# A change to a kernel

A Trainium2 kernel in raw Bass. Each change is traced through the code before it is run; then its result is given, and at the end why.

## The inputs

From the reference program:

~~~python
kernel_name = 'mk_adaln_d1_jaxref_r8_69dcf3'
~~~

The reference program's inputs, by name, type and shape:

~~~text
L0_attn_x: float32 [8, 512, 128]
L0_attn_Wq: float32 [128, 128]
L0_attn_Wk: float32 [128, 128]
L0_attn_Wv: float32 [128, 128]
L0_attn_Wo: float32 [128, 128]
L0_attn_Wg1: float32 [128, 8]
L0_attn_Wg2: float32 [8, 128]
L0_attn_ln_w: float32 [128]
L0_attn_ln_b: float32 [128]
L0_ffn_ln1_w: float32 [128]
L0_ffn_ln1_b: float32 [128]
L0_ffn_w_qkv: float32 [128, 384]
L0_ffn_w_proj: float32 [128, 128]
L0_ffn_ln2_w: float32 [128]
L0_ffn_ln2_b: float32 [128]
L0_ffn_gate_w: float32 [128, 8]
L0_ffn_gate_b: float32 [8]
L0_ffn_w1: float32 [8, 128, 512]
L0_ffn_w2: float32 [8, 512, 128]
L0_c: float32 [8, 128]
L0_wmod: float32 [128, 768]
~~~

## The kernel

This version passes the check below. Parts that the changes do not touch are left out, as marked.

~~~python
from contextlib import ExitStack
import numpy as np
import concourse.bass as bass
from concourse import mybir
F32 = mybir.dt.float32
F32R = mybir.dt.float32r
U32 = mybir.dt.uint32
ALU = mybir.AluOpType
ACT = mybir.ActivationFunctionType
AX = mybir.AxisListType.X
P = 128
HEADS = 16
HD = P // HEADS
E = 8
LN_X, LN_ATTN, LN_X1, LN_H = range(4)
LNS = 4
DVE_STEPS = 72
LAG_S2 = 16 + 8
LAG_PV = 12
EXP_RING = 4
SHIFT = 18
Y_AT = LAG_S2 + LAG_PV + 17
P_AT, PROJ_AT, LN2_AT, T2_AT, LOGITS_AT, ROUTE_AT, COUNT_AT = 2, 5, 10, 18, 20, 22, 29
VALUES_AT = 8
CARRY_AT = 28
LN_SLOTS = 4
CHUNK_AT, UNIT_AT, ATTEND_AT = (86, 1, 9, 20), (0, 1, 2, 4, 6), 8
LN_ATTN_AT, T_ATTN_AT, OUT_AT, X1_AT, LN_X1_AT, LN_H_AT, T_H_AT = 31, 37, 39, 40, 42, 50, 56
KEY_AT = (58, 59, 66, 67, 74, 75, 88, 89)
LN_X_AT, T_X_AT, QKV_AT, GATE_AT, ROPE_AT, T_QK_AT = 58, 65, (67, 68, 70, 71), 72, 74, 80
END = 1000
UNITS = 19
class Stage:
    def __init__(self, steps):
        self.steps, self.at = steps, 0
    def go_on(self, slot):
        while self.at <= slot:
            self.at = next(self.steps, END)
def is_row(row, n):
    return isinstance(row, int) and row == n
EPS = 1e-5
HG = 4
HJ = HEADS // HG
QR = 32
TILES = 32
REGION = (TILES + 1) * P
SLOT_TILES = TILES + E
RING = 8
Z, RESIDUAL, GATE, TOKEN = slice(0, P), slice(P, 2 * P), slice(2 * P, 3 * P), slice(3 * P, 3 * P + 1)
SLOT = 3 * P + 1
TABLE = {}
# ... lines 52 to 58 left out
TABLE_COLS = _at
# ... lines 60 to 88 left out
def build(nc, a, out, scratch, slots):
    B, S, D = a["x"].shape
    NT = S // P
    HID = a["w1"].shape[2]
    HT = HID // P
    NQ = HG * HJ * NT
    SCALE = float(1.0 / np.sqrt(HD))
    assert D == P and S == 512 and HT == 4 and NT == 4 and B * NT == TILES and SLOT_TILES % RING == 0
    with ExitStack() as ctx:
        def sb(name, shape, dt=F32):
            return ctx.enter_context(nc.sbuf_tensor(name, shape, dt))
        def sem(name):
            return ctx.enter_context(nc.semaphore(name))
        table = sb("table", [P, TABLE_COLS])
        def const(name):
            s, n = TABLE[name]
            return table[:, s:s + n]
# ... lines 106 to 162 left out
        negmax = sb("negmax", [P, HG, HJ, NT])
# ... lines 164 to 168 left out
        logits = sb("logits", [P, NT, E])
        best = sb("best", [P, NT])
        onehot = sb("onehot", [P, NT, E])
# ... lines 172 to 206 left out
        bank = ctx.enter_context(nc.psum_tensor("bank", [P, 8, S], F32))
# ... lines 208 to 236 left out
        qT_ready = sem("qT_ready")
        kT_ready = sem("kT_ready")
# ... lines 239 to 243 left out
        gated = sem("gated")
# ... lines 245 to 251 left out
        parts_ready = sem("parts_ready")
        quads_ready = sem("quads_ready")
        max_mm = sem("max_mm")
        max_taken = sem("max_taken")
# ... lines 256 to 264 left out
        y_ready = sem("y_ready")
# ... lines 266 to 299 left out
        N_LOADS = 12
        SA, CA, GA, SB, CB, GB = range(6)
        PREPARED = 1 + 4 + 2 + 2 * HG
        SLOTS = NQ + LAG_S2 + LAG_PV
        KEYS_67 = 6
        def key_bank(r):
            return (6 if r < KEYS_67 else 0) + r % 2
        out_rows = out.rearrange("b s d -> (b s) d")
        block = ctx.enter_context(nc.Block())
        @block.sync
# ... lines 310 to 349 left out
            def softmax_row(i, has_before, has_inputs):
                for g in range(HG):
                    if g == 2 and has_before:
                        sp.wait_ge(scattered, 16 * NT * i)
                        load_gb(i)
                    if g == 2 and has_inputs:
                        next_x(i + 2)
                    if g == 3 and has_inputs:
                        next_mod(i + 2)
                    sp.wait_ge(shiftT_ready, i * HG + g + 1)
                    for j in range(HJ):
                        r = QR * j + 3 * HD
                        sp.dma_start(q_quads[r:r + 2, g, j, :].bitcast(F32),
                                     shiftT[2 * j:2 * j + 2, g % 2, :].bitcast(F32)).then_inc(shift_landed[g % 2], 16)
# ... lines 364 to 396 left out
        def _(pool):
# ... lines 398 to 404 left out
            def rsqrt(ready, done, count):
                pool.wait_ge(ready, count)
                nc.gpsimd.tensor_tensor(rstd[:, :], vareps[:, :], minus_half[:, :], ALU.pow).then_inc(done, 1)
            def query_blocks(row, c):
                if c < 2:
                    pool.wait_ge(qT_ready, row + 1)
                else:
                    pool.wait_ge(unit_mm, row * UNITS + 5 * (c - 1))
                nc.gpsimd.tensor_tensor(q_blocks[:, c % 2], qT[:, c * P:(c + 1) * P].unsqueeze(1)
                                        .broadcast_to([P, HEADS, P]),
                                        const("head_mask").unsqueeze(2).broadcast_to([P, HEADS, P]), ALU.mult)\
                    .then_inc(blocks_ready, 1)
# ... lines 417 to 428 left out
            def query_quads(row, g):
                pool.wait_ge(parts_ready, row * 2 * HG + 2 * g + 2)
                nc.gpsimd.tensor_tensor(q_quads[:, g], kq_parts[:, 2 * g + 1, :].bitcast(F32).unsqueeze(1)
                                        .broadcast_to([P, HJ, S]),
                                        const("quad_mask").unsqueeze(2).broadcast_to([P, HJ, S]), ALU.mult)\
                    .then_inc(quads_ready, 1)
            def cross(row):
# ... lines 436 to 440 left out
                for d0, d1 in ((0, hd2), (hd2, 0)):
                    nc.gpsimd.tensor_tensor(crosses[:, :, :, d0:d0 + hd2], heads[:, :, :, d1:d1 + hd2],
                                            sin[:, :, :, d0:d0 + hd2].broadcast_to([P, NT, 2 * HEADS, hd2]), ALU.mult)\
                        .then_inc(crossed, 1)
            def finish(row):
                pool.wait_ge(norm2_ready, row + 1)
                pool.wait_ge(gb_landed, 16 * row + 16)
                nc.gpsimd.tensor_tensor(rows[:, :, RESIDUAL], h_kept[:, :, :], rows[:, :, GATE], ALU.mult)\
                    .then_inc(kept_step, 1)
                pool.wait_ge(kept_step, row + 1)
                nc.gpsimd.tensor_tensor(rows[:, :, RESIDUAL], rows[:, :, RESIDUAL], x1_kept[:, :, :], ALU.add)\
                    .then_inc(kept, 1)
# ... lines 453 to 458 left out
                                            rows[:, t, :], None).then_inc(scattered, 16)
            def softmax_row(before, after, ahead):
                if after is not None:
                    query_blocks(after, 2)
                if before is not None:
                    rsqrt(var2_ready, rstd2_ready, before + 1)
                if after is not None:
                    query_blocks(after, 3)
                if before is not None:
                    finish(before)
                if after is not None:
# ... lines 470 to 483 left out
                if after is not None:
                    query_quads(after, 2)
                if ahead is not None:
                    query_blocks(ahead, 0)
                    query_blocks(ahead, 1)
                if after is not None:
                    query_quads(after, 3)
            rsqrt(var_ready, rstd_ready, 1)
            pool.wait_ge(loaded, 16 * N_LOADS)
            cross(0)
            query_blocks(0, 0)
            query_blocks(0, 1)
            softmax_row(None, 0, 1)
            softmax_row(None, 1, 2)
            with pool.Fori(1, B - 2) as i:
# ... lines 499 to 516 left out
        def _(act):
# ... lines 518 to 523 left out
            def inputs(row):
                yield T_X_AT + 1
                act.wait_ge(mod_landed, 32 * row + 32)
                copy_T(row, 0, pT, 0, mod_cols[:, 1:2], mod_cols[:, 0:1])
                for t in range(NT):
                    yield QKV_AT[t] + 1
                    act.wait_ge(qkv_mm, row * NT + t + 1)
                    nc.scalar.activation(tanh_qk[:, t, :], bank[:, t % 2, 0:2 * P], ACT.Tanh, scale=0.5)
                    nc.scalar.activation(v[:, t, :], bank[:, t % 2, 2 * P:3 * P], ACT.Identity)
                    nc.scalar.activation(v_heads[:, t].rearrange("p q (j n) -> p q j n", j=HJ)[:, :, :, 0:HD], bank[:, t % 2, 2 * P:3 * P].rearrange(
                        "p (q j d) -> p q j d", q=HG, d=HD), ACT.Identity).then_inc(tanh_ready, 1)
                yield GATE_AT + 1
                act.wait_ge(gate_mm, row + 1)
                nc.scalar.activation(tanh_gateT[:, :], bank[:, 0, :], ACT.Tanh, scale=0.5).then_inc(gate_ready, 1)
                yield T_QK_AT + 1
                act.wait_ge(q_transposed, row + 1)
                nc.scalar.activation(qT[:, :], bank[:, 0, :], ACT.Identity).then_inc(qT_ready, 1)
                yield T_QK_AT + 2
                act.wait_ge(k_transposed, row + 1)
                nc.scalar.activation(kT[:, :], bank[:, 1, :], ACT.Identity).then_inc(kT_ready, 1)
            def linear(row):
                yield T_ATTN_AT + 1
                copy_T(row, 1, pT, 7, ln_cols[:, 0:1], ln_cols[:, 1:2])
                yield T_H_AT + 1
                copy_T(row, 2, hT, 7, ln_cols[:, 2:3], ln_cols[:, 3:4])
            def keys(row):
                for r in range(2 * HG):
                    yield KEY_AT[r] + 1
                    act.wait_ge(qkproj_mm, row * 2 * HG + r + 1)
                    if r >= 2:
                        act.wait_ge(parts_ready, row * 2 * HG + r - 1)
                    sel = const(("k_sel", "q_sel")[r % 2])
                    nc.scalar.activation(rounded[:, r % 2, :], bank[:, key_bank(r), :], ACT.Identity,
                                         scale=sel[:, 0:1], bias=sel[:, 2:3]).then_inc(rounded_ready, 1)
            def values(row):
                yield VALUES_AT + 1
                act.wait_ge(vproj_mm, row + 1)
                nc.scalar.activation(vones[:, :, :, 0:HD],
                                     bank[:, 4, :].rearrange("p (t h d) -> p t h d", h=HEADS, d=HD),
                                     ACT.Identity).then_inc(vones_ready, 1)
            def finish(row):
                yield P_AT + 1
                act.wait_ge(p_transposed, row * 2 + 1)
                nc.scalar.activation(pT[:, :], bank[:, 4, :], ACT.Identity).then_inc(pT_ready, 1)
                yield T2_AT + 1
                act.wait_ge(p_transposed, row * 2 + 2)
                nc.scalar.activation(pT[:, :], bank[:, 4, :], ACT.Identity, scale=ln_cols[:, 4:5],
                                     bias=ln_cols[:, 5:6]).then_inc(pT_ready, 1)
            def carry(row, has_before):
                yield CARRY_AT
                if has_before:
# ... lines 575 to 577 left out
                nc.scalar.activation(x1_kept[:, :, :], x1[:, :, :], ACT.Identity).then_inc(carried, 1)
            def softmax_row(i, *stages):
                stages = [Stage(steps) for steps in stages]
                for s in range(SLOTS):
                    for stage in stages:
                        stage.go_on(s)
                    if i is None:
# ... lines 585 to 593 left out
                    if 0 <= m < NQ:
                        w, j = divmod(m, HJ)
                        act.wait_ge(s2_mm, i * NQ + m + 1)
                        if j == 0 and w >= EXP_RING:
                            act.wait_ge(pv_mm, i * HG * NT + w + 1 - EXP_RING)
# ... lines 599 to 632 left out
        def _(pe):
# ... lines 634 to 642 left out
            def tile(T, t):
                return T[:, t * P:(t + 1) * P]
            def transpose_tiles(b, src, signal):
                for t in range(NT):
                    last = nc.tensor.transpose(tile(bank[:, b, :], t), src(t), ident)
                last.then_inc(signal, 1)
            def unit(row, c, n):
                u = 5 * c + (n if c < NT - 1 or n == 0 else n - 1)
                if u >= 2:
                    pe.wait_ge(unit_taken, row * UNITS + u - 1)
                elif not is_row(row, 0):
                    pe.wait_ge(parts_ready, (row - 1) * 2 * HG + KEYS_67)
                if n == 1:
                    last = mm(bank[:, 6 + u % 2, 0:P], rot[:, c, P:2 * P], v[:, c, :], start=True, stop=True)
                else:
                    if n == 0:
                        pe.wait_ge(blocks_ready, row * NT + c + 1)
                    q = max(n - 1, 0)
                    last = mm(bank[:, 6 + u % 2, :].rearrange("p (h n) -> p h n", n=P), tile(kT, c),
                              q_blocks[:, c % 2].rearrange("p (q j) n -> p j q n", j=4)[:, q], start=True, stop=True)
                last.then_inc(unit_mm, 1)
            def attend(row, c, core):
                if c >= 1:
                    pe.wait_ge(gated, row * NT + c)
                elif is_row(row, 1):
                    pe.wait_ge(gated, NT)
                elif not is_row(row, 0):
                    pe.wait_ge(y_ready, (row - 2) * HG + HG - 1)
                if core is not None and c == NT - 1:
                    pe.wait_ge(shiftT_ready, core * HG + 1)
                if c >= 2:
                    pe.wait_ge(state_ready, row * (NT - 2) + c - 1)
                pe.wait_ge(unit_taken, row * UNITS + min(5 * (c + 1), UNITS))
                if c >= 1:
                    mm(bank[:, 5, 0:P], state[:, c - 1, :], tile(qT, c), start=True, stop=False,
                       skip_group_check=True)
                for n in range(4):
                    for q in range(HG):
                        last = mm(bank[QR * q:QR * (q + 1), 5, 0:P], v_heads[:, c, q, QR * n:QR * (n + 1)],
                                  scores_m[:, n, q, :],
                                  start=c == 0 and n == 0, stop=n == 3, skip_group_check=True)
                last.then_inc(attn_mm, 1)
            def chunk(row, c, core):
                for n in range(5):
                    if n != 1 or c < NT - 1:
                        yield CHUNK_AT[c] + UNIT_AT[n]
                        if c == n == 0:
                            pe.wait_ge(kT_ready, row + 1)
                        unit(row, c, n)
                yield CHUNK_AT[c] + ATTEND_AT
                attend(row, c, core)
            def inputs(row, core):
                yield T_X_AT
                pe.wait_ge(norm_ready, row * LNS + LN_X + 1)
                if core is not None:
                    pe.wait_ge(max_taken, core * NQ + NQ)
                elif row:
                    pe.wait_ge(kT_ready, row)
                transpose_tiles(0, lambda t: norm[:, t, :], transposed)
                for t in range(NT):
                    yield QKV_AT[t]
                    if t == 0:
                        pe.wait_ge(hT_ready, row * 3 + 1)
                    if t >= 2:
                        pe.wait_ge(silu_ready, row * NT + t - 1)
                    mm(bank[:, t % 2, 0:3 * P], tile(pT, t), attn_w[:, 0:3 * P], start=True, stop=True)\
                        .then_inc(qkv_mm, 1)
                yield GATE_AT
                pe.wait_ge(silu_ready, row * NT + NT - 1)
                mm(bank[:, 0, :], attn_w[:, 3 * P:4 * P], pT[:, :], start=True, stop=True).then_inc(gate_mm, 1)
                yield T_QK_AT
                pe.wait_ge(rot_ready, row + 1)
                pe.wait_ge(gate_ready, row + 1)
                transpose_tiles(0, lambda t: rot[:, t, 0:P], q_transposed)
                yield T_QK_AT + 1
                transpose_tiles(1, lambda t: rot[:, t, P:2 * P], k_transposed)
                yield from chunk(row, 0, None)
            def linear(row, core):
                for c in range(1, NT):
                    yield from chunk(row, c, core)
                yield LN_ATTN_AT - 1
                pe.wait_ge(gated, row * NT + NT)
                transpose_tiles(6, lambda t: tile(attnT, t), attn_transposed)
                yield T_ATTN_AT
                pe.wait_ge(norm_ready, row * LNS + LN_ATTN + 1)
                transpose_tiles(7, lambda t: norm[:, t, :], transposed)
                yield OUT_AT
                pe.wait_ge(hT_ready, row * 3 + 2)
                for t in range(NT):
                    last = mm(tile(bank[:, 6, :], t), tile(pT, t), attn_wo[:, :], start=True, stop=True)
                last.then_inc(out_mm, 1)
                yield T_H_AT
                pe.wait_ge(norm_ready, row * LNS + LN_H + 1)
                transpose_tiles(7, lambda t: norm[:, t, :], transposed)
            def keys(row, has_ahead=True):
                for r in range(2 * HG):
                    yield KEY_AT[r]
                    if r == 0:
                        pe.wait_ge(hT_ready, row * 3 + 3)
                    if r >= 2:
                        pe.wait_ge(parts_ready, row * 2 * HG + r - 1)
                    if r >= KEYS_67 and has_ahead:
                        pe.wait_ge((qT_ready, kT_ready)[r % 2], row + 2)
                    mm(bank[:, key_bank(r), :], rep_w[:, 1 - r % 2, r // 2].rearrange("p j c d -> p (j c d)"),
                       hT[:, :], start=True, stop=True).then_inc(qkproj_mm, 1)
            def values(row, has_before):
                yield VALUES_AT
                pe.wait_ge(hT_ready, row * 3 + 3)
                if has_before:
                    pe.wait_ge(x2_ready, row)
                for t in range(NT):
                    last = mm(tile(bank[:, 4, :], t), tile(hT, t), msa_w[:, 2 * P:3 * P], start=True, stop=True)
                last.then_inc(vproj_mm, 1)
            def transpose_y(row, g, b):
                pe.wait_ge(yT_ready, row * HG + g + 1)
                for t in range(NT):
                    last = nc.tensor.transpose(tile(bank[:, b, :], t), tile(yT[:, g], t), ident)
                last.then_inc(y_transposed, 1)
            def outputs(row):
                for g in range(HG - 1):
                    yield Y_AT + 16 * g
                    pe.wait_ge(shiftT_ready, row * HG + min(g + 3, HG))
                    if g >= 1:
                        pe.wait_ge(y_ready, row * HG + g)
                    transpose_y(row, g, 5)
            def finish(row, has_next):
                yield 0
                transpose_y(row, HG - 1, 4)
                yield P_AT
                pe.wait_ge(y_ready, row * HG + HG)
                transpose_tiles(4, lambda t: y[:, t, :], p_transposed)
                yield PROJ_AT
                pe.wait_ge(pT_ready, row * 2 + 1)
                for t in range(NT):
                    last = mm(tile(bank[:, 4, :], t), tile(pT, t), proj_w[:, :], start=True, stop=True)
                last.then_inc(proj_mm, 1)
                yield T2_AT
                pe.wait_ge(norm2_ready, row + 1)
                if has_next:
                    pe.wait_ge(vones_ready, row + 2)
                transpose_tiles(4, lambda t: rows[:, t, Z], p_transposed)
                yield LOGITS_AT
                pe.wait_ge(pT_ready, row * 2 + 2)
                for t in range(NT):
                    last = mm(bank[:, 4, t * E:(t + 1) * E], tile(pT, t), router_w[:, :], start=True, stop=True)
                last.then_inc(logits_mm, 1)
                yield COUNT_AT
                pe.wait_ge(routed, row + 1)
                flat = onehot[:, :, :].rearrange("p t e -> p (t e)")
                mm(bank[:, 4, P:P + NT * E], const("causal"), flat, start=True, stop=True)
                mm(bank[:, 4, 2 * P:2 * P + NT * E], const("ones"), flat, start=True, stop=True).then_inc(counted, 1)
            def k_part(g):
                return kq_parts[:, 2 * g, :]
            def max_scores(i, a):
                g, j, t = a // (HJ * NT), a // NT % HJ, a % NT
                if j == t == 0:
                    pe.wait_ge(quads_ready, i * HG + g + 1)
                if a >= 2:
                    pe.wait_ge(max_taken, i * NQ + a - 1)
                else:
                    pe.wait_ge(parts_ready, i * 2 * HG + KEYS_67 + 1 + a)
                mm(bank[:, a % 2, :], tile(q_quads[:, g, j], t), k_part(g), start=True, stop=True)\
                    .then_inc(max_mm, 1)
            def shift_rows(i, g, has_next):
                pe.wait_ge(shift_ready, i * HG + g + 1)
                if g >= 1:
                    pe.wait_ge(shiftT_ready, i * HG + g)
                if has_next and g < 2:
                    pe.wait_ge(gated, (i + 1) * NT + (3, NT)[g])
                if g == HG - 1:
                    pe.wait_ge(y_ready, i * HG + 1)
                for t in range(NT):
                    last = mm(tile(bank[0:2 * HJ, 5, :], t), shift[:, g, t].rearrange("p j s -> p (j s)"),
                              ident_r[:, :], start=True, stop=True)
                last.then_inc(shift_mm, 1)
            def shifted_scores(i, m):
# ... lines 819 to 821 left out
                if m >= 2:
                    pe.wait_ge(exp_ready, i * NQ + m - 1)
                mm(bank[:, 2 + m % 2, :], tile(k_part(g), t), q_quads[:, g, j],
                   start=True, stop=True).then_inc(s2_mm, 1)
            def weighted_values(i, n, has_before):
                w, j = divmod(n, HJ)
                g, t = divmod(w, NT)
                if j == 0:
                    pe.wait_ge(exp_ready, i * NQ + n + HJ)
                    if g >= 1 and t == 0:
                        pe.wait_ge(yT_ready, i * HG + g)
# ... lines 833 to 837 left out
                          exps[:, w % EXP_RING, j, :], start=t == 0, stop=t == NT - 1)
                if j == HJ - 1:
                    last.then_inc(pv_mm, 1)
            def softmax_row(i, has_before, has_next, *stages):
                stages = [Stage(steps) for steps in stages]
                for s in range(SLOTS):
                    for stage in stages:
                        stage.go_on(s)
                    if i is None:
                        continue
                    if s < NQ:
                        max_scores(i, s)
                    if s % 16 == SHIFT % 16 and SHIFT <= s < SHIFT + 16 * HG:
                        shift_rows(i, (s - SHIFT) // 16, has_next)
                    if 0 <= s - LAG_S2 < NQ:
                        shifted_scores(i, s - LAG_S2)
                    if 0 <= s - LAG_S2 - LAG_PV:
                        weighted_values(i, s - LAG_S2 - LAG_PV, has_before)
                for stage in stages:
                    stage.go_on(END - 1)
            softmax_row(None, False, True, inputs(0, None))
            softmax_row(None, False, True, linear(0, None), inputs(1, None), keys(0))
            softmax_row(0, False, True, values(0, False), linear(1, 0), outputs(0), inputs(2, 0), keys(1))
            with pe.Fori(1, B - 2) as i:
                softmax_row(i, True, True, finish(i - 1, True), values(i, True), linear(i + 1, i), outputs(i),
                            inputs(i + 2, i), keys(i + 1))
            softmax_row(B - 2, True, True, finish(B - 3, True), values(B - 2, True), linear(B - 1, B - 2),
                        outputs(B - 2), keys(B - 1, False))
            softmax_row(B - 1, True, False, finish(B - 2, True), values(B - 1, True), outputs(B - 1))
            softmax_row(None, True, False, finish(B - 1, False))
            def transpose_z(k, r):
                k, r = k + r // RING, r % RING
                pe.wait_ge(z_landed[r], 16 * (k + 1))
                nc.tensor.transpose(bank[:, r % 2, 0:P], z_in[:, r, Z], ident).then_inc(z_mm, 1)
# ... lines 872 to 912 left out
        def _(dve):
            V = nc.vector
# ... lines 915 to 956 left out
            def step(instruction):
                steps[1] += 1
                instruction.then_inc(dve_step, 1)
            def settle():
                dve.wait_ge(dve_step, steps[0] + steps[1])
# ... lines 962 to 995 left out
            def tiles(b):
                return bank[:, b, :].rearrange("p (t n) -> p t n", n=P)
            def take_unit(row, c, n):
                u = 5 * c + (n if c < NT - 1 or n == 0 else n - 1)
                dve.wait_ge(unit_mm, row * UNITS + u + 1)
                if n == 1:
                    V.tensor_tensor(state[:, c, :], bank[:, 6 + u % 2, 0:P], const("blockdiag"), ALU.mult)\
                        .then_inc(unit_taken, 1)
                    if c >= 1:
                        dve.wait_ge(unit_taken, row * UNITS + u + 1)
                        V.tensor_tensor(state[:, c, :], state[:, c, :], state[:, c - 1, :], ALU.add)\
                            .then_inc(state_ready, 1)
                    return
                if n == 0 and c >= 1:
                    dve.wait_ge(attn_mm, row * NT + c)
                V.tensor_tensor(scores_m[:, max(n - 1, 0)],
                                bank[:, 6 + u % 2, :].rearrange("p (h n) -> p h n", n=P),
                                const("causal").unsqueeze(1).broadcast_to([P, 4, P]), ALU.mult)\
                    .then_inc(unit_taken, 1)
            def chunk(row, c):
                for n in range(5):
                    if n != 1 or c < NT - 1:
                        yield CHUNK_AT[c] + UNIT_AT[n] + 1
                        take_unit(row, c, n)
                yield CHUNK_AT[c] + ATTEND_AT + 1
                if c == 0:
                    dve.wait_ge(gate_ready, row + 1)
                dve.wait_ge(attn_mm, row * NT + c + 1)
                at = slice(c * P, (c + 1) * P)
                V.scalar_tensor_tensor(attnT[:, at], tanh_gateT[:, at], 1.0, bank[:, 5, 0:P], ALU.add, ALU.mult)\
                    .then_inc(gated, 1)
            def inputs(row):
                yield LN_X_AT
                dve.wait_ge(x_landed, 16 * row + 16)
                yield from layer_norm(row, LN_X, x, EPS, *((None, 0) if is_row(row, 0) else (transposed, 3 * row)))
                for t in range(NT):
                    yield QKV_AT[t] + 2
                    dve.wait_ge(tanh_ready, row * NT + t + 1)
                    V.scalar_tensor_tensor(silu_qk[:, t, :], tanh_qk[:, t, :], 1.0, bank[:, t % 2, 0:2 * P],
                                           ALU.add, ALU.mult).then_inc(silu_ready, 1)
                yield ROPE_AT
                dve.wait_ge(silu_ready, row * NT + NT)
                step(V.tensor_tensor(rot[:, :, :].rearrange("p t (h d) -> p t h d", d=HD),
                                     silu_qk[:, :, :].rearrange("p t (h d) -> p t h d", d=HD),
                                     const("cos").rearrange("p (t d) -> p t d", d=HD).unsqueeze(2)
                                     .broadcast_to([P, NT, 2 * HEADS, HD]), ALU.mult))
                yield ROPE_AT + 4
                settle()
                dve.wait_ge(crossed, 2 * row + 2)
                V.tensor_tensor(rot[:, :, :], rot[:, :, :], tanh_qk[:, :, :], ALU.add).then_inc(rot_ready, 1)
                yield from chunk(row, 0)
            def linear(row):
                for c in range(1, NT):
                    yield from chunk(row, c)
                yield LN_ATTN_AT
                dve.wait_ge(attn_transposed, row + 1)
                yield from layer_norm(row, LN_ATTN, tiles(6), 4 * EPS, None, 0)
                yield X1_AT
                dve.wait_ge(out_mm, row + 1)
                dve.wait_ge(mod_landed, 32 * row + 32)
                step(V.tensor_tensor(x1_gated, tiles(6), mod_bc[:, 0, :].unsqueeze(1).broadcast_to([P, NT, P]), ALU.mult))
                yield X1_AT + 1
                settle()
                if not is_row(row, 0):
                    dve.wait_ge(carried, 2 * row)
                V.tensor_tensor(x1[:, :, :], x1_gated, x[:, :, :], ALU.add).then_inc(x1_ready, 1)
                yield LN_X1_AT
                dve.wait_ge(x1_ready, row + 1)
                yield from layer_norm(row, LN_X1, x1, EPS, None, 0)
                yield LN_H_AT
                dve.wait_ge(h_ready, row + 1)
                yield from layer_norm(row, LN_H, h, EPS, None, 0)
            def keys(row, core):
                for r in range(2 * HG):
                    yield KEY_AT[r] + 2
                    if core is not None and r % 2 == 0:
                        dve.wait_ge(s2_mm, core * NQ + 16 * (r // 2 + 1))
                    dve.wait_ge(rounded_ready, row * 2 * HG + r + 1)
                    V.scalar_tensor_tensor(kq_parts[:, r, :], bank[:, key_bank(r), :],
                                           const(("k_sel", "q_sel")[r % 2])[:, 1:2],
                                           rounded[:, r % 2, :].bitcast(F32), ALU.mult, ALU.add)\
                        .then_inc(parts_ready, 1)
            def divide(row, g, b):
                heads = slice(g * HJ, (g + 1) * HJ)
                dve.wait_ge(y_transposed, row * HG + g + 1)
                sums = bank[:, b, :].rearrange("p (t h r) -> p t h r", h=HJ, r=QR)
                step(V.reciprocal(recip[:, :, heads], sums[:, :, :, HD]))
                settle()
                V.tensor_tensor(y[:, :, :].rearrange("p t (h d) -> p t h d", d=HD)[:, :, heads], sums[:, :, :, 0:HD],
                                recip[:, :, heads].unsqueeze(3).broadcast_to([P, NT, HJ, HD]), ALU.mult)\
                    .then_inc(y_ready, 1)
            def outputs(row):
                for g in range(HG - 1):
                    yield Y_AT + 16 * g + 1
                    divide(row, g, 5)
            def finish(row):
                yield 1
                divide(row, HG - 1, 4)
                yield PROJ_AT + 1
                dve.wait_ge(proj_mm, row + 1)
# ... lines 1096 to 1111 left out
                step(V.tensor_reduce(best[:, :], logits[:, :, :], AX, ALU.max))
                best_bc = best[:, :].unsqueeze(2).broadcast_to([P, NT, E])
                rank_bc = const("rank").unsqueeze(1).broadcast_to([P, NT, E])
                yield ROUTE_AT + 2
                settle()
                step(V.tensor_tensor(onehot[:, :, :], logits[:, :, :], best_bc, ALU.is_equal))
                yield ROUTE_AT + 3
                settle()
                step(V.tensor_tensor(onehot[:, :, :], onehot[:, :, :], rank_bc, ALU.mult))
                yield ROUTE_AT + 4
                settle()
                step(V.tensor_reduce(best[:, :], onehot[:, :, :], AX, ALU.min))
                yield ROUTE_AT + 5
                settle()
                V.tensor_tensor(onehot[:, :, :], rank_bc, best_bc, ALU.is_equal).then_inc(routed, 1)
                yield COUNT_AT + 1
                dve.wait_ge(counted, row + 1)
                for t in range(NT):
                    if t % 2 == 1:
                        yield COUNT_AT + 1 + (t + 1) // 2
                    step(V.tensor_tensor(cum[:, t + 1, :], cum[:, t, :], bank[:, 4, 2 * P + t * E:2 * P + (t + 1) * E],
                                         ALU.add))
                    settle()
# ... lines 1135 to 1146 left out
                V.tensor_scalar(slot[:, :], slot_f[:, :], 0.0, float(E * REGION - 1), ALU.max, ALU.min)\
                    .then_inc(slots_ready, 1)
            def split_maxima(i, g):
                dve.wait_ge(max_taken, i * NQ + 16 * (g + 1))
                exact = negmax[:, g].rearrange("p j t -> p t j")
                step(V.tensor_copy(shift[:, g, :, :, 0], exact))
                settle()
                V.tensor_tensor(shift[:, g, :, :, 1], exact, shift[:, g, :, :, 0].bitcast(F32),
                                ALU.subtract).then_inc(shift_ready, 1)
            def softmax_row(i, *stages):
                stages = [Stage(steps) for steps in stages]
                for s in range(SLOTS):
                    for stage in stages:
                        stage.go_on(s)
                    if i is not None and s < NQ:
                        g, j, t = s // (HJ * NT), s // NT % HJ, s % NT
                        dve.wait_ge(max_mm, i * NQ + s + 1)
                        V.tensor_reduce(negmax[:, g, j, t:t + 1], bank[:, s % 2, :], AX, ALU.max, negate=True)\
                            .then_inc(max_taken, 1)
                        if s % 16 == 15:
                            split_maxima(i, g)
                for stage in stages:
                    stage.go_on(END - 1)
            dve.wait_ge(cum_ready, 1)
            softmax_row(None, inputs(0))
            softmax_row(None, linear(0), inputs(1), keys(0, None))
            softmax_row(0, linear(1), outputs(0), inputs(2), keys(1, 0))
            so_far = steps[1]
            with dve.Fori(1, B - 2) as i:
                steps[:] = [(i - 1) * DVE_STEPS + so_far, 0]
                softmax_row(i, finish(i - 1), linear(i + 1), outputs(i), inputs(i + 2), keys(i + 1, i))
                assert steps[1] == DVE_STEPS, steps
            steps[:] = [(B - 3) * DVE_STEPS + so_far, 0]
            softmax_row(B - 2, finish(B - 3), linear(B - 1), outputs(B - 2), keys(B - 1, B - 2))
            softmax_row(B - 1, finish(B - 2), outputs(B - 1))
            softmax_row(None, finish(B - 1))
            settle()
            count = [0]
            def route(instruction):
                count[0] += 1
                instruction.then_inc(route_step, 1)
                dve.wait_ge(route_step, count[0])
# ... lines 1189 to 1242 left out
def kernel(**inputs):
# ... lines 1244 to 1257 left out
    aps = {k: nc.dram_tensor("in_" + k, v.shape, F32, kind="ExternalInput").ap() for k, v in arrays.items()}
    out = nc.dram_tensor("out_0", x.shape, F32, kind="ExternalOutput").ap()
    scratch = nc.dram_tensor("modulation", (x.shape[0], 6 * P), F32).ap()
    slots = nc.dram_tensor("slots", (E * REGION + P, SLOT), F32).ap()
# ... lines 1262 to 1265 left out
~~~

## The check

Each version is built for the chip and then run in the instruction-level simulator with its race detector on. The run must end, and the outputs must be finite and agree with the reference within bounds. A version can fail by a data race, a semaphore race, a deadlock, NaN or inf, wrong values, a read of memory that it has not written, or a refusal by the build. The simulator fills memory that was never written with NaN and refuses most reads of bytes that still belong to an earlier tile.

## Change 1, to the kernel above

~~~diff
--- before.py
+++ after.py
@@ -20,13 +20,14 @@
 EXP_RING = 4
 SHIFT = 18
 Y_AT = LAG_S2 + LAG_PV + 17
-P_AT, PROJ_AT, LN2_AT, T2_AT, LOGITS_AT, ROUTE_AT, COUNT_AT = 2, 5, 10, 18, 20, 22, 29
-VALUES_AT = 8
-CARRY_AT = 28
+HEAD = 12
+P_AT, PROJ_AT, LN2_AT, T2_AT, LOGITS_AT, ROUTE_AT, COUNT_AT = 14, 16, 18, 25, 27, 28, 32
+VALUES_AT = 18
+CARRY_AT = 34
 LN_SLOTS = 4
-CHUNK_AT, UNIT_AT, ATTEND_AT = (86, 1, 9, 20), (0, 1, 2, 4, 6), 8
-LN_ATTN_AT, T_ATTN_AT, OUT_AT, X1_AT, LN_X1_AT, LN_H_AT, T_H_AT = 31, 37, 39, 40, 42, 50, 56
-KEY_AT = (58, 59, 66, 67, 74, 75, 88, 89)
+CHUNK_AT, UNIT_AT, ATTEND_AT = (84, 92, 13, 23), (0, 1, 2, 4, 6), (92, HEAD, 21, 31)
+LN_ATTN_AT, T_ATTN_AT, OUT_AT, X1_AT, LN_X1_AT, LN_H_AT, T_H_AT = 34, 40, 42, 43, 45, 53, 59
+KEY_AT = (61, 62, 68, 69, 76, 77, 87, 89)
 LN_X_AT, T_X_AT, QKV_AT, GATE_AT, ROPE_AT, T_QK_AT = 58, 65, (67, 68, 70, 71), 72, 74, 80
 END = 1000
 UNITS = 19
@@ -303,7 +304,13 @@
         SLOTS = NQ + LAG_S2 + LAG_PV
         KEYS_67 = 6
         def key_bank(r):
-            return (6 if r < KEYS_67 else 0) + r % 2
+            return 6 + r % 2 if r < KEYS_67 else 5
+        def max_tile(i, following, s):
+            if i is not None and s < NQ:
+                return i, s
+            if following is not None and s >= SLOTS - HEAD:
+                return following, s - (SLOTS - HEAD)
+            return None, None
         out_rows = out.rearrange("b s d -> (b s) d")
         block = ctx.enter_context(nc.Block())
         @block.sync
@@ -459,11 +466,9 @@
                                             rows[:, t, :], None).then_inc(scattered, 16)
             def softmax_row(before, after, ahead):
                 if after is not None:
-                    query_blocks(after, 2)
+                    query_blocks(after, 3)
                 if before is not None:
                     rsqrt(var2_ready, rstd2_ready, before + 1)
-                if after is not None:
-                    query_blocks(after, 3)
                 if before is not None:
                     finish(before)
                 if after is not None:
@@ -484,15 +489,15 @@
                 if after is not None:
                     query_quads(after, 2)
                 if ahead is not None:
-                    query_blocks(ahead, 0)
-                    query_blocks(ahead, 1)
+                    for c in range(3):
+                        query_blocks(ahead, c)
                 if after is not None:
                     query_quads(after, 3)
             rsqrt(var_ready, rstd_ready, 1)
             pool.wait_ge(loaded, 16 * N_LOADS)
             cross(0)
-            query_blocks(0, 0)
-            query_blocks(0, 1)
+            for c in range(3):
+                query_blocks(0, c)
             softmax_row(None, 0, 1)
             softmax_row(None, 1, 2)
             with pool.Fori(1, B - 2) as i:
@@ -578,7 +583,7 @@
                 nc.scalar.activation(x1_kept[:, :, :], x1[:, :, :], ACT.Identity).then_inc(carried, 1)
             def softmax_row(i, *stages):
                 stages = [Stage(steps) for steps in stages]
-                for s in range(SLOTS):
+                for s in range(HEAD, SLOTS):
                     for stage in stages:
                         stage.go_on(s)
                     if i is None:
@@ -664,11 +669,9 @@
             def attend(row, c, core):
                 if c >= 1:
                     pe.wait_ge(gated, row * NT + c)
-                elif is_row(row, 1):
-                    pe.wait_ge(gated, NT)
                 elif not is_row(row, 0):
-                    pe.wait_ge(y_ready, (row - 2) * HG + HG - 1)
-                if core is not None and c == NT - 1:
+                    pe.wait_ge(parts_ready, row * 2 * HG)
+                if core is not None and c == 2:
                     pe.wait_ge(shiftT_ready, core * HG + 1)
                 if c >= 2:
                     pe.wait_ge(state_ready, row * (NT - 2) + c - 1)
@@ -682,15 +685,11 @@
                                   scores_m[:, n, q, :],
                                   start=c == 0 and n == 0, stop=n == 3, skip_group_check=True)
                 last.then_inc(attn_mm, 1)
-            def chunk(row, c, core):
+            def chunk(row, c):
                 for n in range(5):
                     if n != 1 or c < NT - 1:
                         yield CHUNK_AT[c] + UNIT_AT[n]
-                        if c == n == 0:
-                            pe.wait_ge(kT_ready, row + 1)
                         unit(row, c, n)
-                yield CHUNK_AT[c] + ATTEND_AT
-                attend(row, c, core)
             def inputs(row, core):
                 yield T_X_AT
                 pe.wait_ge(norm_ready, row * LNS + LN_X + 1)
@@ -716,10 +715,22 @@
                 transpose_tiles(0, lambda t: rot[:, t, 0:P], q_transposed)
                 yield T_QK_AT + 1
                 transpose_tiles(1, lambda t: rot[:, t, P:2 * P], k_transposed)
-                yield from chunk(row, 0, None)
+                steps = sorted([(CHUNK_AT[c] + UNIT_AT[n], c, n) for c in range(2) for n in range(5)] +
+                               [(ATTEND_AT[0], 0, None)], key=lambda step: step[:2])
+                for at, c, n in steps:
+                    yield at
+                    if n is None:
+                        attend(row, 0, None)
+                    else:
+                        if c == n == 0:
+                            pe.wait_ge(kT_ready, row + 1)
+                        unit(row, c, n)
             def linear(row, core):
                 for c in range(1, NT):
-                    yield from chunk(row, c, core)
+                    if c >= 2:
+                        yield from chunk(row, c)
+                    yield ATTEND_AT[c]
+                    attend(row, c, core)
                 yield LN_ATTN_AT - 1
                 pe.wait_ge(gated, row * NT + NT)
                 transpose_tiles(6, lambda t: tile(attnT, t), attn_transposed)
@@ -734,15 +745,18 @@
                 yield T_H_AT
                 pe.wait_ge(norm_ready, row * LNS + LN_H + 1)
                 transpose_tiles(7, lambda t: norm[:, t, :], transposed)
-            def keys(row, has_ahead=True):
+            def keys(row):
                 for r in range(2 * HG):
                     yield KEY_AT[r]
                     if r == 0:
                         pe.wait_ge(hT_ready, row * 3 + 3)
                     if r >= 2:
-                        pe.wait_ge(parts_ready, row * 2 * HG + r - 1)
-                    if r >= KEYS_67 and has_ahead:
-                        pe.wait_ge((qT_ready, kT_ready)[r % 2], row + 2)
+                        pe.wait_ge(parts_ready, row * 2 * HG + r - (r <= KEYS_67))
+                    if r == KEYS_67:
+                        if is_row(row, 0):
+                            pe.wait_ge(gated, NT)
+                        else:
+                            pe.wait_ge(y_ready, (row - 1) * HG + HG - 1)
                     mm(bank[:, key_bank(r), :], rep_w[:, 1 - r % 2, r // 2].rearrange("p j c d -> p (j c d)"),
                        hT[:, :], start=True, stop=True).then_inc(qkproj_mm, 1)
             def values(row, has_before):
@@ -766,7 +780,7 @@
                         pe.wait_ge(y_ready, row * HG + g)
                     transpose_y(row, g, 5)
             def finish(row, has_next):
-                yield 0
+                yield HEAD
                 transpose_y(row, HG - 1, 4)
                 yield P_AT
                 pe.wait_ge(y_ready, row * HG + HG)
@@ -793,14 +807,16 @@
                 mm(bank[:, 4, 2 * P:2 * P + NT * E], const("ones"), flat, start=True, stop=True).then_inc(counted, 1)
             def k_part(g):
                 return kq_parts[:, 2 * g, :]
-            def max_scores(i, a):
+            def max_scores(i, a, has_next):
                 g, j, t = a // (HJ * NT), a // NT % HJ, a % NT
                 if j == t == 0:
                     pe.wait_ge(quads_ready, i * HG + g + 1)
                 if a >= 2:
                     pe.wait_ge(max_taken, i * NQ + a - 1)
+                elif has_next:
+                    pe.wait_ge((qT_ready, kT_ready)[a], i + 2)
                 else:
-                    pe.wait_ge(parts_ready, i * 2 * HG + KEYS_67 + 1 + a)
+                    pe.wait_ge(max_taken, i * NQ)
                 mm(bank[:, a % 2, :], tile(q_quads[:, g, j], t), k_part(g), start=True, stop=True)\
                     .then_inc(max_mm, 1)
             def shift_rows(i, g, has_next):
@@ -808,7 +824,7 @@
                 if g >= 1:
                     pe.wait_ge(shiftT_ready, i * HG + g)
                 if has_next and g < 2:
-                    pe.wait_ge(gated, (i + 1) * NT + (3, NT)[g])
+                    pe.wait_ge(gated, (i + 1) * NT + (2, NT)[g])
                 if g == HG - 1:
                     pe.wait_ge(y_ready, i * HG + 1)
                 for t in range(NT):
@@ -838,15 +854,16 @@
                           exps[:, w % EXP_RING, j, :], start=t == 0, stop=t == NT - 1)
                 if j == HJ - 1:
                     last.then_inc(pv_mm, 1)
-            def softmax_row(i, has_before, has_next, *stages):
+            def softmax_row(i, following, has_before, has_next, has_ahead, *stages):
                 stages = [Stage(steps) for steps in stages]
-                for s in range(SLOTS):
+                for s in range(HEAD, SLOTS):
                     for stage in stages:
                         stage.go_on(s)
+                    row, a = max_tile(i, following, s)
+                    if row is not None:
+                        max_scores(row, a, has_ahead)
                     if i is None:
                         continue
-                    if s < NQ:
-                        max_scores(i, s)
                     if s % 16 == SHIFT % 16 and SHIFT <= s < SHIFT + 16 * HG:
                         shift_rows(i, (s - SHIFT) // 16, has_next)
                     if 0 <= s - LAG_S2 < NQ:
@@ -855,16 +872,16 @@
                         weighted_values(i, s - LAG_S2 - LAG_PV, has_before)
                 for stage in stages:
                     stage.go_on(END - 1)
-            softmax_row(None, False, True, inputs(0, None))
-            softmax_row(None, False, True, linear(0, None), inputs(1, None), keys(0))
-            softmax_row(0, False, True, values(0, False), linear(1, 0), outputs(0), inputs(2, 0), keys(1))
+            softmax_row(None, None, False, False, False, inputs(0, None))
+            softmax_row(None, 0, False, True, True, linear(0, None), inputs(1, None), keys(0))
+            softmax_row(0, 1, False, True, True, values(0, False), linear(1, 0), outputs(0), inputs(2, 0), keys(1))
             with pe.Fori(1, B - 2) as i:
-                softmax_row(i, True, True, finish(i - 1, True), values(i, True), linear(i + 1, i), outputs(i),
-                            inputs(i + 2, i), keys(i + 1))
-            softmax_row(B - 2, True, True, finish(B - 3, True), values(B - 2, True), linear(B - 1, B - 2),
-                        outputs(B - 2), keys(B - 1, False))
-            softmax_row(B - 1, True, False, finish(B - 2, True), values(B - 1, True), outputs(B - 1))
-            softmax_row(None, True, False, finish(B - 1, False))
+                softmax_row(i, i + 1, True, True, True, finish(i - 1, True), values(i, True), linear(i + 1, i),
+                            outputs(i), inputs(i + 2, i), keys(i + 1))
+            softmax_row(B - 2, B - 1, True, True, False, finish(B - 3, True), values(B - 2, True),
+                        linear(B - 1, B - 2), outputs(B - 2), keys(B - 1))
+            softmax_row(B - 1, None, True, False, False, finish(B - 2, True), values(B - 1, True), outputs(B - 1))
+            softmax_row(None, None, True, False, False, finish(B - 1, False))
             def transpose_z(k, r):
                 k, r = k + r // RING, r % RING
                 pe.wait_ge(z_landed[r], 16 * (k + 1))
@@ -1017,7 +1034,7 @@
                     if n != 1 or c < NT - 1:
                         yield CHUNK_AT[c] + UNIT_AT[n] + 1
                         take_unit(row, c, n)
-                yield CHUNK_AT[c] + ATTEND_AT + 1
+            def gate(row, c):
                 if c == 0:
                     dve.wait_ge(gate_ready, row + 1)
                 dve.wait_ge(attn_mm, row * NT + c + 1)
@@ -1043,10 +1060,20 @@
                 settle()
                 dve.wait_ge(crossed, 2 * row + 2)
                 V.tensor_tensor(rot[:, :, :], rot[:, :, :], tanh_qk[:, :, :], ALU.add).then_inc(rot_ready, 1)
-                yield from chunk(row, 0)
+                steps = sorted([(CHUNK_AT[c] + UNIT_AT[n] + 1, c, n) for c in range(2) for n in range(5)] +
+                               [(ATTEND_AT[0] + 1, 0, None)], key=lambda step: step[:2])
+                for at, c, n in steps:
+                    yield at
+                    if n is None:
+                        gate(row, 0)
+                    else:
+                        take_unit(row, c, n)
             def linear(row):
                 for c in range(1, NT):
-                    yield from chunk(row, c)
+                    if c >= 2:
+                        yield from chunk(row, c)
+                    yield ATTEND_AT[c] + 1
+                    gate(row, c)
                 yield LN_ATTN_AT
                 dve.wait_ge(attn_transposed, row + 1)
                 yield from layer_norm(row, LN_ATTN, tiles(6), 4 * EPS, None, 0)
@@ -1089,7 +1116,7 @@
                     yield Y_AT + 16 * g + 1
                     divide(row, g, 5)
             def finish(row):
-                yield 1
+                yield HEAD + 1
                 divide(row, HG - 1, 4)
                 yield PROJ_AT + 1
                 dve.wait_ge(proj_mm, row + 1)
@@ -1112,23 +1139,21 @@
                 step(V.tensor_reduce(best[:, :], logits[:, :, :], AX, ALU.max))
                 best_bc = best[:, :].unsqueeze(2).broadcast_to([P, NT, E])
                 rank_bc = const("rank").unsqueeze(1).broadcast_to([P, NT, E])
+                settle()
+                step(V.tensor_tensor(onehot[:, :, :], logits[:, :, :], best_bc, ALU.is_equal))
                 yield ROUTE_AT + 2
                 settle()
-                step(V.tensor_tensor(onehot[:, :, :], logits[:, :, :], best_bc, ALU.is_equal))
+                step(V.tensor_tensor(onehot[:, :, :], onehot[:, :, :], rank_bc, ALU.mult))
+                settle()
+                step(V.tensor_reduce(best[:, :], onehot[:, :, :], AX, ALU.min))
                 yield ROUTE_AT + 3
-                settle()
-                step(V.tensor_tensor(onehot[:, :, :], onehot[:, :, :], rank_bc, ALU.mult))
-                yield ROUTE_AT + 4
-                settle()
-                step(V.tensor_reduce(best[:, :], onehot[:, :, :], AX, ALU.min))
-                yield ROUTE_AT + 5
                 settle()
                 V.tensor_tensor(onehot[:, :, :], rank_bc, best_bc, ALU.is_equal).then_inc(routed, 1)
                 yield COUNT_AT + 1
                 dve.wait_ge(counted, row + 1)
                 for t in range(NT):
-                    if t % 2 == 1:
-                        yield COUNT_AT + 1 + (t + 1) // 2
+                    if t == 2:
+                        yield COUNT_AT + 2
                     step(V.tensor_tensor(cum[:, t + 1, :], cum[:, t, :], bank[:, 4, 2 * P + t * E:2 * P + (t + 1) * E],
                                          ALU.add))
                     settle()
@@ -1153,33 +1178,34 @@
                 settle()
                 V.tensor_tensor(shift[:, g, :, :, 1], exact, shift[:, g, :, :, 0].bitcast(F32),
                                 ALU.subtract).then_inc(shift_ready, 1)
-            def softmax_row(i, *stages):
+            def softmax_row(i, following, *stages):
                 stages = [Stage(steps) for steps in stages]
-                for s in range(SLOTS):
+                for s in range(HEAD, SLOTS):
                     for stage in stages:
                         stage.go_on(s)
-                    if i is not None and s < NQ:
-                        g, j, t = s // (HJ * NT), s // NT % HJ, s % NT
-                        dve.wait_ge(max_mm, i * NQ + s + 1)
-                        V.tensor_reduce(negmax[:, g, j, t:t + 1], bank[:, s % 2, :], AX, ALU.max, negate=True)\
+                    row, a = max_tile(i, following, s)
+                    if row is not None:
+                        g, j, t = a // (HJ * NT), a // NT % HJ, a % NT
+                        dve.wait_ge(max_mm, row * NQ + a + 1)
+                        V.tensor_reduce(negmax[:, g, j, t:t + 1], bank[:, a % 2, :], AX, ALU.max, negate=True)\
                             .then_inc(max_taken, 1)
-                        if s % 16 == 15:
-                            split_maxima(i, g)
+                        if a % 16 == 15:
+                            split_maxima(row, g)
                 for stage in stages:
                     stage.go_on(END - 1)
             dve.wait_ge(cum_ready, 1)
-            softmax_row(None, inputs(0))
-            softmax_row(None, linear(0), inputs(1), keys(0, None))
-            softmax_row(0, linear(1), outputs(0), inputs(2), keys(1, 0))
+            softmax_row(None, None, inputs(0))
+            softmax_row(None, 0, linear(0), inputs(1), keys(0, None))
+            softmax_row(0, 1, linear(1), outputs(0), inputs(2), keys(1, 0))
             so_far = steps[1]
             with dve.Fori(1, B - 2) as i:
                 steps[:] = [(i - 1) * DVE_STEPS + so_far, 0]
-                softmax_row(i, finish(i - 1), linear(i + 1), outputs(i), inputs(i + 2), keys(i + 1, i))
+                softmax_row(i, i + 1, finish(i - 1), linear(i + 1), outputs(i), inputs(i + 2), keys(i + 1, i))
                 assert steps[1] == DVE_STEPS, steps
             steps[:] = [(B - 3) * DVE_STEPS + so_far, 0]
-            softmax_row(B - 2, finish(B - 3), linear(B - 1), outputs(B - 2), keys(B - 1, B - 2))
-            softmax_row(B - 1, finish(B - 2), outputs(B - 1))
-            softmax_row(None, finish(B - 1))
+            softmax_row(B - 2, B - 1, finish(B - 3), linear(B - 1), outputs(B - 2), keys(B - 1, B - 2))
+            softmax_row(B - 1, None, finish(B - 2), outputs(B - 1))
+            softmax_row(None, None, finish(B - 1))
             settle()
             count = [0]
             def route(instruction):
~~~

### Trace

1. Hunks in order.
- Constants: HEAD=12; finish, values, carry, chunk, layer-norm and key slots move; ATTEND_AT becomes four absolute slots.
- `key_bank`: r=6,7 use PSUM bank 5 instead of 0/1. `max_tile` maps slots 88..99 to tiles 0..11 of the following row.
- Pool: `query_blocks` c=2 moves to the ahead row; c=3 stays first (`q_blocks`, `blocks_ready`).
- ACT, PE and DVE loops start at 12.
- PE `attend`: bank 5 waits change to `parts_ready`, and `shiftT_ready` moves to c=2. `chunk` loses its attend; `inputs` merges the units of c=0,1 with attend 0; `linear` keeps attend 1 and chunks 2,3.
- PE `keys`, `max_scores` and `shift_rows`: new waits (`gated`, `y_ready`, `qT_ready`, `kT_ready`, `max_taken`).
- DVE: `gate` split off, merged steps, shorter routing yields, max loop over `max_tile`.

2. Tile coverage. NQ=64 and SLOTS=100. Slots 88..99 of row i give a=0..11 of row i+1; slots 12..63 of the next call give a=12..63. Row 0 gets its first twelve from the None call with `following`=0. Row B-1 gets them from the B-2 call. PE and DVE share `max_tile`, so `max_mm` and `max_taken` counts match. `split_maxima` fires at a=15, slot 15, before shift at 18.

3. Banks 0/1. Can tile 0 of row i+1 overwrite a live bank? It waits `(qT_ready, kT_ready)[a], i + 2` with i meaning the following row, so value i+3 in outer terms. `inputs(i+2)` raises both to i+3 through ACT's last reads of banks 0 and 1 (slots 81, 82). In the None call with `following`=0 row 0 waits for 2, which `inputs(1)` supplies. In the B-2 call there is no inputs stage; the wait is `max_taken` (B-1)*64, all of row B-2. In reverse, `inputs(i+2, i)` at 65 waits `max_taken` i*64+64. Closed both ways.

4. Bank 5 for keys. PE r=6 at 87 waits `y_ready` (row-1)*4+3, the g=2 divide at DVE slot 86; row 0 waits `gated` 4. r=7 waits `row*8 + 7` since `(r <= KEYS_67)` is 0, so part 6 has been read. Attend 0 of row i+2 at 92 waits `parts_ready` (i+2)*8, all keys through row i+1; for row 1 that is 8. Closed in the steady state.

5. Bank 5 in the last row. `shift_rows(B-1, 0)` has has_next False and no direct wait on the last part. It waits `shift_ready`, incremented by a DVE instruction after the key-7 part and after several completed DVE steps. The Trainium skill (PSUM page) calls the VectorE queue strict FIFO. The kernel relies on the same in-order finish on ACT: `tanh_ready` hangs on only the third activation, while the first writes `tanh_qk` and reads the bank. A small doubt remains about the detector.

6. Bank 5 among attends and shifts. Attend 1 runs at 12, its gate at DVE 13; shift 0 at 18 waits `gated` (i+1)*4+2. Attend 2 at 21 waits `shiftT_ready` core*4+1. Attend 3 at 31, gate at 32, shift 1 at 34 waits (i+1)*4+4. Shifts 2,3 and outputs keep their waits. Every change of bank 5 user has a covering wait.

7. `scores_m`, one buffer. Could chunk 1's first score overwrite scores attend 0 still reads? At 92 the sorted key puts (92,0) before (92,1), and DVE n=0 with c=1 waits `attn_mm` row*4+1. Its scores persist to attend 1 at slot 12, which waits `unit_taken` row*19+10; chunk 2 at DVE 14 waits `attn_mm` row*4+2. `state[1]` is written at 94, read by attend 2 behind `state_ready` row*2+1. `state[0]` is covered by `unit_taken`.

8. `q_blocks`. c=2 reuses slot 0 and waits `unit_mm` row*19+5, the end of chunk 0 at PE 90. c=3 reuses slot 1 and waits row*19+10, PE 98. Order stays 0,1,2,3, so `row * NT + c + 1` holds. For row 0 the third block waits on units that PE issues in its first call. `cross(0)` and the first two blocks come earlier, so nothing that those units wait for is held behind it.

9. Cycle at 87..92. PE 88 needs quads 0 of row i+1, which come from parts 0,1 (DVE 63, 64). Pool's quads 0 and 1 are in omitted lines. Quads 2, printed before `query_blocks(ahead, ...)`, wait only on part 5 at DVE 79. PE 89 key 7 needs DVE part 6 at 89, behind max 0 (PE 88), unit n=3 (PE 88), `s2_mm` 64 (PE 87) and ACT 88. PE 92 needs part 7 at DVE 91, which needs ACT 90 from PE 89 and max 2 from PE 90. Each dependency points backward. Pool's quads 3, behind the c=2 block, need PE 90 and part 7; PE wants them at a=48, slot 48 of the next call. No cycle.

10. Finish stages. PE: transpose at 12, P at 14 after the DVE divide at 13, projection at 16 after ACT 15. Values at 18 waits `x2_ready`; its DVE lines follow slot 17 and are omitted. If they ended at slot 19, DVE slot 18 would want max 18, which PE issues after values. The printed lines do not show such a yield. LN2 at 18, T2 at 25 and logits at 27 feed the routing slots. `routed` is at DVE 31 before PE 32; `counted` is waited at DVE 33. The number of `step` calls is unchanged, so 72 holds.

11. Layer norms. LN_H moves to 53 and LN_X stays at 58, five slots apart instead of eight. Could they overlap in shared `vareps` and `rstd`? `layer_norm` is omitted. The printed `LN_SLOTS = 4` is compatible with five, but its use is unseen. LN_ATTN to T_ATTN and LN_H to T_H remain six slots. The carry at 34 precedes DVE's x1 write at 44, which still waits `carried`.

12. Operands. `negmax[:, 0]` is written from slot 88, while `split_maxima(i, 0)` read it at slot 15 on the same engine. `q_quads` group 0 of row i+1 is rewritten only after part 0's `s2_mm` wait for 16 tiles, as needed. Shift rows land by DMA only after that group's maxima, so the early tiles read masked zeros there. All PSUM targets stay within one 512-column bank; no new engine or dtype combination appears.

13. Weighing. No printed line gives a certain fault. The riskiest new access is the key product into bank 5 at 87, closed by `y_ready` (row-1)*4+3 before it and by `parts_ready` row*8 before attend 0. Residual risk is a stall at slot 18 or a layer-norm overlap in omitted lines. The forecast is that the version passes.

Verdict before the run: it passes the check (chance of passing: 79 in 100).

### Result

The version passed the check.

## Why change 1 passed

A near version deadlocked:

~~~text
DeadlockException: Deadlock detected!
simulate(): machine quiescent with 51 timeline(s) still parked — deadlock:
  core 0 I-1030: parked on SemWait { wait: SyncWait { sync_type: semaphore, id: 118, ant_name: Some("transposed"), wait_mode: sem_ge_imm, wait_value: Some(2), wait_reg: None }, receive_overhead_ns: 8 }
  core 0 I-2257: parked on SemWait { wait: SyncWait { sync_type: semaphore, id: 134, ant_name: Some("unit_taken"), wait_mode: sem_ge_imm, wait_value: Some(6), wait_reg: None }, receive_overhead_ns: 29 }
[cut]
~~~

From that version to this one:

~~~diff
--- before.py
+++ after.py
@@ -26,7 +26,7 @@
 CARRY_AT = 34
 LN_SLOTS = 4
-CHUNK_AT, UNIT_AT, ATTEND_AT = (84, 91, 13, 23), (0, 1, 2, 4, 6), (94, HEAD, 21, 31)
+CHUNK_AT, UNIT_AT, ATTEND_AT = (84, 92, 13, 23), (0, 1, 2, 4, 6), (92, HEAD, 21, 31)
 LN_ATTN_AT, T_ATTN_AT, OUT_AT, X1_AT, LN_X1_AT, LN_H_AT, T_H_AT = 34, 40, 42, 43, 45, 53, 59
-KEY_AT = (61, 62, 68, 69, 76, 77, 88, 91)
+KEY_AT = (61, 62, 68, 69, 76, 77, 87, 89)
 LN_X_AT, T_X_AT, QKV_AT, GATE_AT, ROPE_AT, T_QK_AT = 58, 65, (67, 68, 70, 71), 72, 74, 80
 END = 1000
@@ -717,5 +717,5 @@
                 transpose_tiles(1, lambda t: rot[:, t, P:2 * P], k_transposed)
                 steps = sorted([(CHUNK_AT[c] + UNIT_AT[n], c, n) for c in range(2) for n in range(5)] +
-                               [(ATTEND_AT[0], 0, None)], key=lambda step: step[0])
+                               [(ATTEND_AT[0], 0, None)], key=lambda step: step[:2])
                 for at, c, n in steps:
                     yield at
@@ -1062,5 +1062,5 @@
                 V.tensor_tensor(rot[:, :, :], rot[:, :, :], tanh_qk[:, :, :], ALU.add).then_inc(rot_ready, 1)
                 steps = sorted([(CHUNK_AT[c] + UNIT_AT[n] + 1, c, n) for c in range(2) for n in range(5)] +
-                               [(ATTEND_AT[0] + 1, 0, None)], key=lambda step: step[0])
+                               [(ATTEND_AT[0] + 1, 0, None)], key=lambda step: step[:2])
                 for at, c, n in steps:
                     yield at
~~~

The easiest break was a cycle between the early units of chunk 1 and attend 0. DVE's `take_unit` for c=1, n=0 (u=5) overwrites `scores_m`, so it waits `attn_mm` row*4+1. On PE, u=7 waits `unit_taken` row*19+6, which includes the take of u=5. The code's rule: PE must issue attend 0 before u=7.

The near version had chunk 1 at 91 and attend 0 at 94. Its PE reached u=7 at 93, before the attend. For row 0 that wait is `unit_taken` 6, the value on which I-2257 is parked. DVE likely sat at `attn_mm` 1; the shown part of the message does not name that wait. The `transposed` wait for 2 is likely downstream.

Here `ATTEND_AT[0]` is 92 and chunk 1 starts at 92, so u=7 comes at 94, after attend 0. Of the unit takes, the attend itself needs only `unit_taken` row*19+5, chunk 0's five.

The earlier attend needs earlier keys. It waits `parts_ready` row*8. With key 7 at 91 its part would come at DVE slot 93, behind `gate`, which waits for this same attend (not run). With `KEY_AT` 87 and 89, part 7 comes at DVE 91.

On a chip. No chip run of this version is shown, and a pass in the simulator leaves that open.

The trace in hindsight. The forecast was right. Step 9 decided it: it traced the attend at 92 back through part 7 at DVE 91 and key 7 at PE 89. Step 7 quoted the `attn_mm` row*4+1 wait but used it only for overwriting, and never joined it to PE's u=7 wait on `unit_taken` row*19+6, the near version's cycle. Step 1 misdescribed one move without effect on the forecast: `query_blocks(after, 3)` did not stay first, it moved from behind the `rsqrt` call to the front. Steps 9, 10 and 11 leaned on left-out lines for the first quads, `x2_ready` and the layer norms; step 5 left a doubt about the detector. The pass settles these for the simulated run only.

To carry over. When software-pipelined stages are moved to new slots, write out each engine's issue order and check that the matmul which frees a shared buffer is issued before the first matmul whose wait counts the take blocked on that buffer.
